# A change to a kernel

A Trainium2 kernel in Tile for eight cores. Each change is traced through the code before it is run; then its result is given, and at the end why.

## The inputs

From the reference program:

~~~python
kernel_name = 'mk_seq_postln_d1_jaxref_r8_1ad984'
~~~

The reference program's inputs, by name, type and shape, before any split over the cores:

~~~text
L0_attn_x: bfloat16 [8, 512, 256]
L0_attn_Wq: bfloat16 [256, 256]
L0_attn_Wk: bfloat16 [64, 256]
L0_attn_Wv: bfloat16 [64, 256]
L0_attn_Wo: bfloat16 [256, 256]
L0_ffn_w_gate: bfloat16 [256, 1024]
L0_ffn_w_up: bfloat16 [256, 1024]
L0_ffn_w_down: bfloat16 [1024, 256]
~~~

## The kernel

This version passes the check below.

~~~python
import numpy as np
import ml_dtypes
import concourse.bass as bass
import concourse.tile as tile
from concourse import mybir
BF = mybir.dt.bfloat16
F32 = mybir.dt.float32
A = mybir.AluOpType
F = mybir.ActivationFunctionType
SCALE = 8.0 ** -0.5
EPS = 1e-5
S, D, H, G = 512, 256, 32, 8
SETS = [(0, 0), (0, 1), (0, 2), (1, 0), (1, 1), (1, 2), (2, 0), (2, 1)]
BLOCKS = [(0, 128), (128, 128), (256, 128), (384, 128)]
def input_shard_spec():
    return {"L0_attn_x": (("core_a", "core_b", "hbm"), None, None)}
def _consts():
    ident = np.eye(128, dtype=np.float32)
    pq = np.zeros((128, 256), np.float32)
    for i in range(3):
        for r in range(4):
            for d in range(8):
                rho, col = 32 * i + 8 * r + d, 32 * r + 8 * i + d
                pq[rho, col] = 1.0
                e, sgn = (d - 4, 1.0) if d >= 4 else (d + 4, -1.0)
                pq[32 * i + 8 * r + e, 128 + col] = sgn
    pkv = np.zeros((128, 192), np.float32)
    for g in range(G):
        for d in range(8):
            c = 8 * g + d
            pkv[c, c] = 1.0
            e, sgn = (d - 4, 1.0) if d >= 4 else (d + 4, -1.0)
            pkv[8 * g + e, 64 + c] = sgn
            pkv[64 + c, 128 + c] = 1.0
    sel = np.zeros((128, 8, 128), np.float32)
    ones = np.zeros((128, 24), np.float32)
    par_of = (np.arange(128) // 32) % 2
    ones[:, 16] = par_of == 0
    ones[:, 17] = par_of == 1
    for s, (t, i) in enumerate(SETS):
        for r in range(4):
            for d in range(8):
                sel[8 * s + d, s, 32 * r + 8 * i + d] = 1.0
                sel[64 + 8 * s + d, s, 32 * r + 8 * i + d] = 1.0
            ones[32 * r + 24 + i, 2 * s + r % 2] = 1.0
            ones[32 * r + 27 + i, 2 * s + r % 2] = 1.0
    inv = 1.0 / 10000.0 ** (np.arange(0, 8, 2, dtype=np.float32) / 8)
    fr = np.einsum("i,j->ij", np.arange(S, dtype=np.float32), inv.astype(np.float32))
    emb = np.concatenate([fr, fr], -1)
    cos = np.tile(np.cos(emb).T, (16, 1))
    sin = np.tile(np.sin(emb).T, (16, 1))
    kcs = np.concatenate([cos[:64], sin[64:]], 0)
    return ident, pq, pkv, ones, cos, sin, kcs, sel
def kernel(tc, ins, outs):
    nc = tc.nc
    out = outs[0]
    x = ins["L0_attn_x"]
    ident, pq, pkv, ones, cos, sin, kcs, sel = _consts()
    bf = ml_dtypes.bfloat16
    cat = lambda *ps: np.ascontiguousarray(np.concatenate(ps, 1))
    c_a = nc.inline_tensor(cat(ident, pkv).astype(bf), name="c_a")
    c_b = nc.inline_tensor(cat(kcs).astype(bf), name="c_b")
    c_c = nc.inline_tensor(cat(pq, cos[:, :128], sin[:, :128], sel[:, 0, :]).astype(bf), name="c_c")
    c_d = nc.inline_tensor(cat(cos[:, 128:], sin[:, 128:]).astype(bf), name="c_d")
    c_e = nc.inline_tensor(np.ascontiguousarray(sel[:, 1:].reshape(128, 896)).astype(bf), name="c_e")
    c_f = nc.inline_tensor(np.ascontiguousarray(ones), name="c_f")
    import contextlib
    with contextlib.ExitStack() as es:
        cp = es.enter_context(tc.tile_pool(name="const", bufs=1))
        wp = es.enter_context(tc.tile_pool(name="work", bufs=2))
        pp = es.enter_context(tc.tile_pool(name="probs", bufs=4))
        psS = es.enter_context(tc.tile_pool(name="psS", bufs=2, space=bass.MemoryType.PSUM))
        psM = es.enter_context(tc.tile_pool(name="psM", bufs=4, space=bass.MemoryType.PSUM))
        ms = contextlib.ExitStack()
        ms.enter_context(tc.manual_schedule(engines={mybir.EngineType.PE, mybir.EngineType.Activation, mybir.EngineType.DVE, mybir.EngineType.Pool}))
        ca = cp.tile([128, 320], BF, name="ca")
        kcst = cp.tile([128, S], BF, name="kcst")
        cc_ = cp.tile([128, 640], BF, name="cc_")
        trig = cp.tile([128, 2, 384], BF, name="trig")
        selt = cp.tile([128, 7, 128], BF, name="selt")
        onesf = cp.tile([128, 24], F32, name="onesf")
        xs = cp.tile([128, 4, D], BF, name="xs")
        wq = cp.tile([96, 3, D], BF, name="wq")
        wkv = cp.tile([128, D], BF, name="wkv")
        wo = cp.tile([128, 2, D], BF, name="wo")
        wg = cp.tile([128, 2, 1024], BF, name="wg")
        wu = cp.tile([128, 2, 1024], BF, name="wu")
        wd = cp.tile([128, 2, 4, D], BF, name="wd")
        xv = x[0, :, :].rearrange("(t p) d -> p t d", p=128)
        nc.scalar.dma_start(out=ca[:], in_=c_a[:, :])
        nc.sync.dma_start(out=wkv[:64, :], in_=ins["L0_attn_Wk"][:, :])
        nc.sync.dma_start(out=wkv[64:, :], in_=ins["L0_attn_Wv"][:, :])
        nc.scalar.dma_start(out=xs[:, 0:2, :], in_=xv[:, 0:2, :])
        nc.sync.dma_start(out=xs[:, 2:4, :], in_=xv[:, 2:4, :])
        nc.scalar.dma_start(out=kcst[:], in_=c_b[:, :])
        nc.sync.dma_start(out=wq[:, 0:2, :], in_=ins["L0_attn_Wq"][0:192, :].rearrange("(t p) d -> p t d", p=96))
        nc.sync.dma_start(out=cc_[:], in_=c_c[:, :])
        nc.sync.dma_start(out=onesf[:], in_=c_f[:, :])
        nc.sync.dma_start(out=wq[:64, 2, :], in_=ins["L0_attn_Wq"][192:256, :])
        nc.sync.dma_start(out=selt[:], in_=c_e[:, :].rearrange("p (a s) -> p a s", a=7))
        nc.sync.dma_start(out=trig[:], in_=c_d[:, :].rearrange("p (a s) -> p a s", a=2))
        nc.sync.dma_start(out=wo[:], in_=ins["L0_attn_Wo"][:, :].rearrange("(t p) d -> p t d", p=128))
        nc.sync.dma_start(out=wg[:], in_=ins["L0_ffn_w_gate"][:, :].rearrange("(t p) i -> p t i", p=128))
        nc.sync.dma_start(out=wu[:], in_=ins["L0_ffn_w_up"][:, :].rearrange("(t p) i -> p t i", p=128))
        nc.sync.dma_start(out=wd[:], in_=ins["L0_ffn_w_down"][:, :].rearrange("(h j r) n -> j h r n", h=2, r=4))
        idt = ca[:, 0:128]
        pkvt = ca[:, 128:320]
        pqt = cc_[:, 0:256]
        trig0 = cc_[:, 256:512].rearrange("p (a s) -> p a s", a=2)
        sel0 = cc_[:, 512:640]
        zero = cp.tile([128, 512], BF, name="zero")
        nc.vector.memset(zero[:], 0.0)
        mhalf = cp.tile([128, 1], F32, name="mhalf")
        nc.gpsimd.memset(mhalf[:], -0.5)
        id2 = cp.tile([128, 128], BF, name="id2")
        nc.gpsimd.tensor_scalar(id2[:], idt, 2.0, None, op0=A.mult)
        xT = cp.tile([128, 2, S], BF, name="xT")
        wqT = cp.tile([128, 3, 2, 256], BF, name="wqT")
        wkvT = cp.tile([128, 2, 192], BF, name="wkvT")
        woT = cp.tile([128, 2, D], BF, name="woT")
        QT = cp.tile([128, 3, S], BF, name="QT")
        KR = cp.tile([128, S], BF, name="KR")
        KF = cp.tile([128, 8, S], BF, name="KF")
        KP = [[cp.tile([128, S], BF, name="KP%d_%d" % (i, j)) for j in range(2)] for i in range(8)]
        V = cp.tile([128, 4, G, 9], BF, name="V")
        nc.gpsimd.memset(V[:, :, :, 8:9], 1.0)
        work = [0.0]
        def mm(o_, l_, r_, start, stop):
            nc.tensor.matmul(o_, l_, r_, start=start, stop=stop)
            n = 1
            for k in r_.shape[1:]:
                n *= k
            work[0] += n * l_.shape[0] / 128.0
        def tr(o_, i_, id_):
            nc.tensor.transpose(o_, i_, id_)
            work[0] += i_.shape[1] * i_.shape[0] / 128.0
        def warm(dst, n):
            nc.tensor.matmul(dst, zero[:, 0:128], zero[:, 0:n], start=True, stop=True)
            work[0] += n
        du = psM.tile([128, 512], F32, name="du", tag="om")
        for _ in range(6):
            warm(du[:], 512)
        pkw = psM.tile([128, 2, 192], F32, name="pkw", tag="om")
        for kt in range(2):
            mm(pkw[:, kt, :], wkv[:, kt * 128:(kt + 1) * 128], pkvt, True, True)
        nc.vector.tensor_copy(wkvT[:], pkw[:])
        pt = [psM.tile([128, 2, 256], BF, name="ptx", tag="om") for _ in range(2)]
        for hf in range(2):
            for tt in range(2):
                for kt in range(2):
                    tr(pt[hf][:, kt, tt * 128:(tt + 1) * 128], xs[:, 2 * hf + tt, kt * 128:(kt + 1) * 128], idt)
        nc.vector.tensor_copy(xT[:, :, 0:256], pt[0][:])
        nc.scalar.copy(xT[:, :, 256:512], pt[1][:])
        scA = psS.tile([128, 1024], F32, name="sc", tag="sc")
        scB = psS.tile([128, 1024], F32, name="sc", tag="sc")
        def wq_t(t, dst):
            n = 96 if t < 2 else 64
            for kt in range(2):
                mm(dst[:, kt * 256:(kt + 1) * 256], wq[:n, t, kt * 128:(kt + 1) * 128], pqt[:n, :], True, True)
        def q_mm(t, c0, cn, da, dr):
            for o_, lo in ((da, 0), (dr, 128)):
                for kt in range(2):
                    mm(o_, wqT[:, t, kt, lo:lo + 128], xT[:, kt, c0:c0 + cn], kt == 0, kt == 1)
        def q_rope(dst, pa, pr, shape, cos_, sin_):
            ta = wp.tile([128, 384], BF, name="ta")
            tb = wp.tile([128, 384], BF, name="tb")
            n = 1
            for k in shape:
                n *= k
            va, vb = ta[:, 0:n], tb[:, 0:n]
            if len(shape) == 2:
                va, vb = (v.rearrange("p (t q) -> p t q", t=shape[0]) for v in (va, vb))
            nc.vector.tensor_tensor(va, pa, cos_, op=A.mult)
            nc.vector.tensor_tensor(vb, pr, sin_, op=A.mult)
            nc.vector.tensor_tensor(dst, va, vb, op=A.add)
        pka = psM.tile([128, 512], F32, name="pka", tag="om")
        for hf in range(2):
            for kt in range(2):
                mm(pka[:, hf * 256:(hf + 1) * 256], wkvT[:, kt, 0:128], xT[:, kt, hf * 256:(hf + 1) * 256], kt == 0, kt == 1)
        for hf in range(2):
            cs = slice(hf * 256, (hf + 1) * 256)
            nc.vector.tensor_tensor(KR[:, cs], pka[:, cs], kcst[:, cs], op=A.mult)
        wq_t(0, scA[:, 0:512])
        nc.scalar.copy(wqT[:, 0].rearrange("p k c -> p (k c)"), scA[:, 0:512])
        wq_t(1, scA[:, 512:1024])
        nc.scalar.copy(wqT[:, 1].rearrange("p k c -> p (k c)"), scA[:, 512:1024])
        pk = psM.tile([128, 512], F32, name="pk", tag="om")
        mm(pk[:], sel0, KR[:], True, True)
        q_mm(0, 0, 128, scB[:, 0:128], scB[:, 128:256])
        wq_t(2, scB[:, 512:1024])
        nc.scalar.activation(KP[0][0][:], pk[:], F.Identity, scale=onesf[:, 16:17], bias=onesf[:, 0:1])
        q_rope(QT[:, 0, 0:128], scB[:, 0:128], scB[:, 128:256], (128,), trig0[:, 0, :], trig0[:, 1, :])
        nc.scalar.copy(wqT[:, 2].rearrange("p k c -> p (k c)"), scB[:, 512:1024])
        nc.vector.tensor_scalar(KP[0][1][:], pk[:], onesf[:, 17:18], onesf[:, 1:2], op0=A.mult, op1=A.add)
        def setup_rest():
            def kp_set(s, tag, engs):
                pk = psM.tile([128, 512], F32, name="pk", tag="om")
                mm(pk[:], selt[:, s - 1, :], KR[:], True, True)
                nc.vector.tensor_copy(KF[:, s, :], pk[:])
                for par in range(2):
                    engs[par].tensor_scalar(KP[s][par][:], KF[:, s, :], onesf[:, 16 + par:17 + par], onesf[:, 2 * s + par:2 * s + par + 1], op0=A.mult, op1=A.add)
            kp_set(1, "u", (nc.vector, nc.vector))
            pv = psM.tile([128, 4, 64], F32, name="pv", tag="om")
            for kt in range(4):
                for k2 in range(2):
                    mm(pv[:, kt, :], xT[:, k2, kt * 128:(kt + 1) * 128], wkvT[:, k2, 128:192], k2 == 0, k2 == 1)
            nc.vector.tensor_copy(V[:, :, :, 0:8], pv[:].rearrange("p k (g d) -> p k g d", g=G))
            yield
            kp_set(2, "om", (nc.vector, nc.gpsimd))
            yield
            kp_set(3, "om", (nc.gpsimd, nc.gpsimd))
            yield
            pa = psM.tile([128, 2, 128], F32, name="pa", tag="om")
            pr = psM.tile([128, 2, 128], F32, name="pr", tag="om")
            for t in (1, 2):
                q_mm(t, 0, 128, pa[:, t - 1, :], pr[:, t - 1, :])
            q_rope(QT[:, 1:3, 0:128], pa[:], pr[:], (2, 128), *(trig0[:, k:k + 1, :].to_broadcast([128, 2, 128]) for k in range(2)))
            yield
            tag = ["g", "u"]
            for step in (4, 5, "q0", 6, "q1", 7, "q2"):
                if isinstance(step, int):
                    kp_set(step, "om", (nc.gpsimd, nc.gpsimd))
                else:
                    t = int(step[1])
                    pa = psM.tile([128, 384], F32, name="pa", tag="om")
                    pr = psM.tile([128, 384], F32, name="pr", tag="om")
                    for o_, lo in ((pa, 0), (pr, 128)):
                        for kt in range(2):
                            mm(o_[:], wqT[:, t, kt, lo:lo + 128], xT[:, kt, 128:512], kt == 0, kt == 1)
                        if lo == 0:
                            yield
                    q_rope(QT[:, t, 128:512], pa[:], pr[:], (384,), trig[:, 0, :], trig[:, 1, :])
                yield
            woP = cp.tile([128, 2, 2, 128], BF, name="woP")
            for ot in range(2):
                nc.gpsimd.tensor_copy(woP[:, ot].rearrange("p j (h d) -> p j h d", d=8), wo[:, ot, :].rearrange("p (h j d) -> p j h d", j=2, d=8))
            yield
            pt = psM.tile([128, 2, D], BF, name="pto", tag="om")
            for kt in range(2):
                for ot in range(2):
                    tr(pt[:, kt, ot * 128:(ot + 1) * 128], woP[:, ot, kt, :], idt)
            nc.vector.tensor_copy(woT[:], pt[:])
        def scores_exp(b0, bn, heads, pad):
            sc = psS.tile([128, 1024], F32, name="sc", tag="sc")
            if pad > 0:
                warm(sc[:, 0:pad], pad)
            scv = sc[:].rearrange("p (b k j q) -> p b k j q", b=2, k=4, q=bn)
            for kt in range(4):
                for j in range(len(heads) // 2):
                    for b in range(2):
                        s, r = divmod(heads[j], 4)
                        p = 64 * b
                        mm(scv[:, b, kt, j, :], KP[s][r][p:p + 64, kt * 128:(kt + 1) * 128],
                           QT[p:p + 64, SETS[s][0], b0:b0 + bn], True, True)
            pr = pp.tile([128, 1024], BF, name="pr")
            nc.scalar.activation(pr[:], sc[:], F.Exp, scale=SCALE)
            return pr[:].rearrange("p (b k n) -> p b k n", b=2, k=4)
        def av(o, pr, heads, bn):
            for b in range(2):
                h = heads[0] + 2 * b
                for kt in range(4):
                    mm(o[:, h if bn == 128 else h // 2, :], pr[:, b, kt, :], V[:, kt, h // 4, :], kt == 0, kt == 3)
        def layernorm(dst, y, bn, eps):
            st = wp.tile([128, 6], F32, name="st")
            mv = wp.tile([128, 2], F32, name="mv")
            ve = wp.tile([128, 1], F32, name="ve")
            rs = wp.tile([128, 1], F32, name="rs")
            nc.vector.bn_stats(st[:bn, :], y)
            nc.vector.bn_aggr(mv[:bn, :], st[:bn, :])
            nc.vector.tensor_scalar(ve[:bn, :], mv[:bn, 1:2], eps, None, op0=A.add)
            nc.gpsimd.tensor_tensor(rs[:bn, :], ve[:bn, :], mhalf[:bn, :], op=A.pow)
            nc.vector.tensor_scalar(dst, y, mv[:bn, 0:1], rs[:bn, :], op0=A.subtract, op1=A.mult)
        ffn_done = [0]
        tail = [False]
        def post(bi, o):
            b0, bn = BLOCKS[bi]
            last = bi == len(BLOCKS) - 1
            def gap(n=1):
                for _ in range(n):
                    yield
            nh = H if bn == 128 else H // 2
            rd = wp.tile([128, H], F32, name="rd")
            on = wp.tile([128, 256], BF, name="on")
            nc.vector.reciprocal(rd[:, :nh], o[:, :, 8])
            if bn == 128:
                onv = on[:].rearrange("p (j h d) -> p h j d", j=2, d=8)
                ov = o[:].rearrange("p (h j) e -> p h j e", j=2)[:, :, :, 0:8]
                rv = rd[:].rearrange("p (h j) -> p h j", j=2).unsqueeze(3).to_broadcast([128, 16, 2, 8])
            else:
                onv = on[:, 0:128].rearrange("p (h d) -> p h d", d=8)
                ov = o[:, :, 0:8]
                rv = rd[:, :nh].unsqueeze(2).to_broadcast([128, nh, 8])
            nc.vector.tensor_tensor(onv, ov, rv, op=A.mult)
            yield from gap(3 if bn == 128 else 2)
            pt = psM.tile([128, 2, 128], BF, name="pt2", tag="om")
            if bn == 128:
                for j in range(2):
                    tr(pt[:, j, :], on[:, j * 128:(j + 1) * 128], idt)
            else:
                tr(pt[:, :, 0:64], on[:, 0:128], idt)
            oT = wp.tile([128, 2, 128], BF, name="oT")
            nc.vector.tensor_copy(oT[:, :, :bn], pt[:, :, :bn])
            yield from gap()
            pw = psM.tile([128, D], F32, name="pwo", tag="om")
            for kt in range(2):
                mm(pw[:bn, kt * 128:(kt + 1) * 128], xT[:, kt, b0:b0 + bn], idt, kt == 0, False)
            for kt in range(2):
                mm(pw[:bn, :], oT[:, kt, :bn], woT[:, kt, :], False, kt == 1)
            x1 = wp.tile([128, D], BF, name="x1", bufs=3)
            layernorm(x1[:bn, :], pw[:bn, :], bn, EPS)
            yield from gap(3)
            pt = psM.tile([128, 2, 128], BF, name="pt3", tag="om")
            for kt in range(2):
                tr(pt[:, kt, :bn], x1[:bn, kt * 128:(kt + 1) * 128], idt[:bn, :bn])
            x1T = wp.tile([128, 2, 128], BF, name="x1T")
            nc.vector.tensor_copy(x1T[:, :, :bn], pt[:, :, :bn])
            yield from gap()
            while ffn_done[0] < bi:
                yield
            if last:
                yield from ffn_last(b0, x1T)
                return
            hs = []
            for hf in range(2):
                pg = psM.tile([128, 512], F32, name="pg", tag="om")
                pgv = pg[:].rearrange("p (r q) -> p r q", r=4)
                for r0 in (0, 2):
                    gate_up(pgv, wg, [(hf, r0), (hf, r0 + 1)], r0, x1T, 0, 128)
                    yield
                th = wp.tile([128, 512], F32, name="th")
                nc.scalar.activation(th[:], pg[:], F.Tanh, scale=0.5)
                pu = psM.tile([128, 512], F32, name="pu", tag="om")
                puv = pu[:].rearrange("p (r q) -> p r q", r=4)
                gate_up(puv, wu, [(hf, 0), (hf, 1)], 0, x1T, 0, 128)
                yield
                gate_up(puv, wu, [(hf, 2), (hf, 3)], 2, x1T, 0, 128)
                g1 = wp.tile([128, 512], F32, name="g1")
                h = wp.tile([128, 512], F32, name="h")
                a = wp.tile([128, 512], F32, name="a")
                nc.vector.scalar_tensor_tensor(g1[:], th[:], 1.0, pg[:], op0=A.add, op1=A.mult)
                nc.vector.tensor_tensor(h[:], g1[:], pu[:], op=A.mult)
                nc.vector.tensor_scalar(a[:].bitcast(mybir.dt.int32), h[:].bitcast(mybir.dt.int32), 0x7FFFFFFF, None, op0=A.bitwise_and)
                if hf == 1:
                    ffn_done[0] += 1
                yield
                hs.append(sparsify(h, a, 1, 128, nc.gpsimd))
            yield from gap(1)
            pd = psM.tile([128, D], F32, name="pd", tag="om")
            for kt in range(2):
                mm(pd[:, kt * 128:(kt + 1) * 128], x1T[:, kt, :], id2[:], kt == 0, False)
            for hf in range(2):
                for r in range(4):
                    mm(pd[:], hs[hf][:, 0, r, :], wd[:, hf, r, :], False, hf == 1 and r == 3)
                    if r == 1:
                        yield
                if hf == 0:
                    yield from gap(3)
            finish(bi, pd, b0, 128)
            yield
        def gate_up(dst, w, tiles, k0, x1T, q0, qn):
            for k, (hf, r) in enumerate(tiles):
                for kt in range(2):
                    mm(dst[:, k0 + k, :], w[:, kt, bass.ds(hf * 512 + r, 128, step=4)], x1T[:, kt, q0:q0 + qn], kt == 0, kt == 1)
        def sparsify(h, a, g, n, eng):
            av_ = a[:].rearrange("p (g u v q) -> p g u v q", g=g, u=2, v=2)
            mx = wp.tile([128, 256], F32, name="mx")
            mn = wp.tile([128, 256], F32, name="mn")
            mxv, mnv = (t[:].rearrange("p (g u q) -> p g u q", g=g, u=2) for t in (mx, mn))
            nc.vector.tensor_tensor(mxv, av_[:, :, :, 0, :], av_[:, :, :, 1, :], op=A.max)
            nc.vector.tensor_tensor(mnv, av_[:, :, :, 0, :], av_[:, :, :, 1, :], op=A.min)
            lo = wp.tile([128, 128], F32, name="lo")
            hi = wp.tile([128, 128], F32, name="hi")
            th2 = wp.tile([128, 128], F32, name="th2")
            lov, hiv = (t[:].rearrange("p (g q) -> p g q", g=g) for t in (lo, hi))
            nc.vector.tensor_tensor(lov, mxv[:, :, 0], mxv[:, :, 1], op=A.min)
            nc.vector.tensor_tensor(hiv, mnv[:, :, 0], mnv[:, :, 1], op=A.max)
            nc.vector.tensor_tensor(th2[:], lo[:], hi[:], op=A.max)
            mk = wp.tile([128, g, 4, n], BF, name="mk", tag="mk")
            a4, h4 = (t[:].rearrange("p (g r q) -> p g r q", g=g, r=4) for t in (a, h))
            thb = th2[:].rearrange("p (g q) -> p g q", g=g).unsqueeze(2).to_broadcast([128, g, 4, n])
            nc.vector.tensor_tensor(mk[:], a4, thb, op=A.is_ge)
            hh = wp.tile([128, g, 4, n], BF, name="hh", tag="hh", bufs=3)
            if eng is None:
                for k in range(g):
                    nc.vector.tensor_tensor(hh[:, k], mk[:, k], h4[:, k], op=A.mult)
            else:
                eng.tensor_tensor(hh[:], mk[:], h4, op=A.mult)
            return hh
        def finish(i, pd, t0, n):
            ob = cp.tile([n, D], BF, name="ob%d" % i)
            layernorm(ob[:], pd[:n, :], n, 4 * EPS)
            ev = every[i]
            coll.remote_dma_broadcast_einops(ev[:], ob[:], remote_sem=coll.sems[i], repeat="R p f -> S p R f")
            coll.wait_inc(coll.sems[i], 16, acquire=[ev[:]])
            nc.sync.dma_start(out=out[:, t0:t0 + n, :].rearrange("r p f -> p r f"), in_=ev[:])
        def ffn_last(b0, x1T):
            hs = []
            for tk in range(2):
                q0 = 64 * tk
                gu = psS.tile([128, 2, 512], F32, name="gu", tag="sc")
                allt = [(hf, r) for hf in range(2) for r in range(4)]
                gate_up(gu[:, 0].rearrange("p (k q) -> p k q", k=8), wg, allt, 0, x1T, q0, 64)
                th = wp.tile([128, 512], F32, name="th")
                nc.scalar.activation(th[:], gu[:, 0], F.Silu)
                gate_up(gu[:, 1].rearrange("p (k q) -> p k q", k=8), wu, allt, 0, x1T, q0, 64)
                h = wp.tile([128, 512], F32, name="h")
                a = wp.tile([128, 512], F32, name="a")
                nc.vector.scalar_tensor_tensor(h[:], th[:], 2.0, gu[:, 1], op0=A.mult, op1=A.mult)
                nc.scalar.activation(a[:], h[:], F.Abs)
                hs.append((h, a))
                yield
            for tk in range(2):
                q0 = 64 * tk
                hh = sparsify(*hs[tk], 2, 64, None if tk else nc.gpsimd)
                pd = psM.tile([128, D], F32, name="pd", tag="om")
                for kt in range(2):
                    mm(pd[:64, kt * 128:(kt + 1) * 128], x1T[:, kt, q0:q0 + 64], id2[:], kt == 0, False)
                for hf in range(2):
                    for r in range(4):
                        mm(pd[:64, :], hh[:, hf, r, :], wd[:, hf, r, :], False, hf == 1 and r == 3)
                finish(3 + tk, pd, b0 + q0, 64)
                yield
        every = [cp.tile([n, 8, D], BF, name="every%d" % i) for i, n in enumerate((128, 128, 128, 64, 64))]
        coll = es.enter_context(tc.collective(replica_groups=[list(range(8))], shared_outs=[e[:] for e in every], sems=5))
        chunks = []
        for bi, (b0, bn) in enumerate(BLOCKS):
            if bn == 128:
                hl = [[4 * s + par, 4 * s + par + 2] for s in range(8) for par in range(2)]
            else:
                hl = [[4 * s + r for r in range(4)] for s in range(8)]
            for heads in hl:
                chunks.append((bi, b0, bn, heads, heads is hl[-1]))
        LAG = 2
        os_, prs = {}, {}
        active = [setup_rest()]
        def advance():
            for g in reversed(list(active)):
                if next(g, "end") == "end":
                    active.remove(g)
        def do_av(c):
            bi, b0, bn, heads, last = chunks[c]
            if bi not in os_:
                os_[bi] = psM.tile([128, H if bn == 128 else H // 2, 9], F32, name="o", tag="om")
            av(os_[bi], prs.pop(c), heads, bn)
            if last:
                active.append(post(bi, os_[bi]))
        for c, (bi, b0, bn, heads, last) in enumerate(chunks):
            pad = 0 if c == 0 else int(min(512, max(0, 950 - work[0])))
            work[0] = -pad
            prs[c] = scores_exp(b0, bn, heads, pad)
            if c >= LAG:
                do_av(c - LAG)
            advance()
        for c in range(len(chunks) - LAG, len(chunks)):
            do_av(c)
        ms.close()
        tail[0] = True
        while active:
            for g in reversed(list(active)):
                with tc.high_priority() if g is active[-1] else contextlib.nullcontext():
                    if next(g, "end") == "end":
                        active.remove(g)
~~~

## The check

Each version is built for the chip and then run in the instruction-level simulator with its race detector on. The run must end, and the outputs must be finite and agree with the reference within bounds. A version can fail by a data race, a semaphore race, a deadlock, NaN or inf, wrong values, a read of memory that it has not written, or a refusal by the build. The simulator fills memory that was never written with NaN and refuses most reads of bytes that still belong to an earlier tile. Tile gives a tile its slot at its first write; tiles of one tag take their slots in the order in which the code first writes them, while other ready work may be reordered; a deadlock over slots is found when the kernel is built.

## Change 1, to the kernel above

~~~diff
--- before.py
+++ after.py
@@ -11,6 +11,7 @@
 EPS = 1e-5
 S, D, H, G = 512, 256, 32, 8
 SETS = [(0, 0), (0, 1), (0, 2), (1, 0), (1, 1), (1, 2), (2, 0), (2, 1)]
+TAIL = [(1, 0), (1, 2), (1, 3), (1, 2), (1, 2), (1, 2), (1, 1)]
 BLOCKS = [(0, 128), (128, 128), (256, 128), (384, 128)]
 def input_shard_spec():
     return {"L0_attn_x": (("core_a", "core_b", "hbm"), None, None)}
@@ -231,14 +232,10 @@
                             yield
                     q_rope(QT[:, t, 128:512], pa[:], pr[:], (384,), trig[:, 0, :], trig[:, 1, :])
                 yield
-            woP = cp.tile([128, 2, 2, 128], BF, name="woP")
-            for ot in range(2):
-                nc.gpsimd.tensor_copy(woP[:, ot].rearrange("p j (h d) -> p j h d", d=8), wo[:, ot, :].rearrange("p (h j d) -> p j h d", j=2, d=8))
-            yield
             pt = psM.tile([128, 2, D], BF, name="pto", tag="om")
             for kt in range(2):
                 for ot in range(2):
-                    tr(pt[:, kt, ot * 128:(ot + 1) * 128], woP[:, ot, kt, :], idt)
+                    tr(pt[:, kt, ot * 128:(ot + 1) * 128], wo[:, ot, kt * 128:(kt + 1) * 128], idt)
             nc.vector.tensor_copy(woT[:], pt[:])
         def scores_exp(b0, bn, heads, pad):
             sc = psS.tile([128, 1024], F32, name="sc", tag="sc")
@@ -260,66 +257,77 @@
                 h = heads[0] + 2 * b
                 for kt in range(4):
                     mm(o[:, h if bn == 128 else h // 2, :], pr[:, b, kt, :], V[:, kt, h // 4, :], kt == 0, kt == 3)
-        def layernorm(dst, y, bn, eps):
+        def ln_stats(y, n, eps):
             st = wp.tile([128, 6], F32, name="st")
             mv = wp.tile([128, 2], F32, name="mv")
             ve = wp.tile([128, 1], F32, name="ve")
             rs = wp.tile([128, 1], F32, name="rs")
-            nc.vector.bn_stats(st[:bn, :], y)
-            nc.vector.bn_aggr(mv[:bn, :], st[:bn, :])
-            nc.vector.tensor_scalar(ve[:bn, :], mv[:bn, 1:2], eps, None, op0=A.add)
-            nc.gpsimd.tensor_tensor(rs[:bn, :], ve[:bn, :], mhalf[:bn, :], op=A.pow)
-            nc.vector.tensor_scalar(dst, y, mv[:bn, 0:1], rs[:bn, :], op0=A.subtract, op1=A.mult)
+            nc.vector.bn_stats(st[:n, :], y)
+            nc.vector.bn_aggr(mv[:n, :], st[:n, :])
+            nc.vector.tensor_scalar(ve[:n, :], mv[:n, 1:2], eps, None, op0=A.add)
+            nc.gpsimd.tensor_tensor(rs[:n, :], ve[:n, :], mhalf[:n, :], op=A.pow)
+            return mv, rs
+        def ln_apply(dst, y, n, mr):
+            nc.vector.tensor_scalar(dst, y, mr[0][:n, 0:1], mr[1][:n, :], op0=A.subtract, op1=A.mult)
         ffn_done = [0]
         tail = [False]
+        du_t = []
+        def warm_tail(n):
+            if not du_t:
+                du_t.append(psM.tile([128, 512], F32, name="dut", tag="om"))
+            for _ in range(n):
+                warm(du_t[0][:], 512)
         def post(bi, o):
-            b0, bn = BLOCKS[bi]
+            b0 = BLOCKS[bi][0]
             last = bi == len(BLOCKS) - 1
             def gap(n=1):
-                for _ in range(n):
-                    yield
-            nh = H if bn == 128 else H // 2
+                if not last:
+                    for _ in range(n):
+                        yield
             rd = wp.tile([128, H], F32, name="rd")
             on = wp.tile([128, 256], BF, name="on")
-            nc.vector.reciprocal(rd[:, :nh], o[:, :, 8])
-            if bn == 128:
-                onv = on[:].rearrange("p (j h d) -> p h j d", j=2, d=8)
-                ov = o[:].rearrange("p (h j) e -> p h j e", j=2)[:, :, :, 0:8]
-                rv = rd[:].rearrange("p (h j) -> p h j", j=2).unsqueeze(3).to_broadcast([128, 16, 2, 8])
+            nc.vector.reciprocal(rd[:], o[:, :, 8])
+            nc.vector.tensor_tensor(on[:].rearrange("p (h d) -> p h d", d=8), o[:, :, 0:8], rd[:].unsqueeze(2).to_broadcast([128, H, 8]), op=A.mult)
+            if last:
+                warm_tail(2)
+            yield
+            yield from gap()
+            pt = psM.tile([128, 2, 128], BF, name="pt2", tag="om")
+            for kt in range(2):
+                tr(pt[:, kt, :], on[:, kt * 128:(kt + 1) * 128], idt)
+            oT = wp.tile([128, 2, 128], BF, name="oT")
+            if last:
+                nc.scalar.copy(oT[:], pt[:])
             else:
-                onv = on[:, 0:128].rearrange("p (h d) -> p h d", d=8)
-                ov = o[:, :, 0:8]
-                rv = rd[:, :nh].unsqueeze(2).to_broadcast([128, nh, 8])
-            nc.vector.tensor_tensor(onv, ov, rv, op=A.mult)
-            yield from gap(3 if bn == 128 else 2)
-            pt = psM.tile([128, 2, 128], BF, name="pt2", tag="om")
-            if bn == 128:
-                for j in range(2):
-                    tr(pt[:, j, :], on[:, j * 128:(j + 1) * 128], idt)
-            else:
-                tr(pt[:, :, 0:64], on[:, 0:128], idt)
-            oT = wp.tile([128, 2, 128], BF, name="oT")
-            nc.vector.tensor_copy(oT[:, :, :bn], pt[:, :, :bn])
+                nc.vector.tensor_copy(oT[:], pt[:])
             yield from gap()
             pw = psM.tile([128, D], F32, name="pwo", tag="om")
             for kt in range(2):
-                mm(pw[:bn, kt * 128:(kt + 1) * 128], xT[:, kt, b0:b0 + bn], idt, kt == 0, False)
-            for kt in range(2):
-                mm(pw[:bn, :], oT[:, kt, :bn], woT[:, kt, :], False, kt == 1)
+                mm(pw[:, kt * 128:(kt + 1) * 128], xT[:, kt, b0:b0 + 128], idt, kt == 0, False)
+            if last:
+                warm_tail(1)
+            for kt in range(2):
+                mm(pw[:], oT[:, kt, :], woT[:, kt, :], False, kt == 1)
             x1 = wp.tile([128, D], BF, name="x1", bufs=3)
-            layernorm(x1[:bn, :], pw[:bn, :], bn, EPS)
-            yield from gap(3)
+            mr = ln_stats(pw[:], 128, EPS)
+            yield
+            ln_apply(x1[:], pw[:], 128, mr)
+            yield from gap(2)
             pt = psM.tile([128, 2, 128], BF, name="pt3", tag="om")
-            for kt in range(2):
-                tr(pt[:, kt, :bn], x1[:bn, kt * 128:(kt + 1) * 128], idt[:bn, :bn])
+            if last:
+                warm_tail(5)
+            for kt in range(2):
+                tr(pt[:, kt, :], x1[:, kt * 128:(kt + 1) * 128], idt)
             x1T = wp.tile([128, 2, 128], BF, name="x1T")
-            nc.vector.tensor_copy(x1T[:, :, :bn], pt[:, :, :bn])
-            yield from gap()
+            if last:
+                nc.scalar.copy(x1T[:], pt[:])
+                warm_tail(2)
+                yield from ffn_last(b0, x1T)
+                return
+            nc.vector.tensor_copy(x1T[:], pt[:])
+            yield
             while ffn_done[0] < bi:
                 yield
-            if last:
-                yield from ffn_last(b0, x1T)
-                return
             hs = []
             for hf in range(2):
                 pg = psM.tile([128, 512], F32, name="pg", tag="om")
@@ -343,8 +351,12 @@
                 if hf == 1:
                     ffn_done[0] += 1
                 yield
-                hs.append(sparsify(h, a, 1, 128, nc.gpsimd))
-            yield from gap(1)
+                hh = wp.tile([128, 1, 4, 128], BF, name="hh", tag="hh", bufs=3)
+                for _ in sparsify(hh, h, a, 1, 128, nc.gpsimd):
+                    if hf == 1 and tail[0]:
+                        yield
+                hs.append(hh)
+            yield
             pd = psM.tile([128, D], F32, name="pd", tag="om")
             for kt in range(2):
                 mm(pd[:, kt * 128:(kt + 1) * 128], x1T[:, kt, :], id2[:], kt == 0, False)
@@ -354,72 +366,93 @@
                     if r == 1:
                         yield
                 if hf == 0:
-                    yield from gap(3)
-            finish(bi, pd, b0, 128)
+                    yield from gap(3 if not tail[0] else 1)
+            ob = cp.tile([128, D], BF, name="ob%d" % bi)
+            mr = ln_stats(pd[:], 128, 4 * EPS)
+            yield
+            ln_apply(ob[:], pd[:], 128, mr)
+            yield
+            send(bi, ob, b0, 128)
             yield
         def gate_up(dst, w, tiles, k0, x1T, q0, qn):
             for k, (hf, r) in enumerate(tiles):
                 for kt in range(2):
                     mm(dst[:, k0 + k, :], w[:, kt, bass.ds(hf * 512 + r, 128, step=4)], x1T[:, kt, q0:q0 + qn], kt == 0, kt == 1)
-        def sparsify(h, a, g, n, eng):
+        def sparsify(hh, h, a, g, n, eng):
             av_ = a[:].rearrange("p (g u v q) -> p g u v q", g=g, u=2, v=2)
             mx = wp.tile([128, 256], F32, name="mx")
             mn = wp.tile([128, 256], F32, name="mn")
             mxv, mnv = (t[:].rearrange("p (g u q) -> p g u q", g=g, u=2) for t in (mx, mn))
-            nc.vector.tensor_tensor(mxv, av_[:, :, :, 0, :], av_[:, :, :, 1, :], op=A.max)
-            nc.vector.tensor_tensor(mnv, av_[:, :, :, 0, :], av_[:, :, :, 1, :], op=A.min)
             lo = wp.tile([128, 128], F32, name="lo")
             hi = wp.tile([128, 128], F32, name="hi")
             th2 = wp.tile([128, 128], F32, name="th2")
             lov, hiv = (t[:].rearrange("p (g q) -> p g q", g=g) for t in (lo, hi))
-            nc.vector.tensor_tensor(lov, mxv[:, :, 0], mxv[:, :, 1], op=A.min)
-            nc.vector.tensor_tensor(hiv, mnv[:, :, 0], mnv[:, :, 1], op=A.max)
-            nc.vector.tensor_tensor(th2[:], lo[:], hi[:], op=A.max)
             mk = wp.tile([128, g, 4, n], BF, name="mk", tag="mk")
             a4, h4 = (t[:].rearrange("p (g r q) -> p g r q", g=g, r=4) for t in (a, h))
             thb = th2[:].rearrange("p (g q) -> p g q", g=g).unsqueeze(2).to_broadcast([128, g, 4, n])
+            nc.vector.tensor_tensor(mxv, av_[:, :, :, 0, :], av_[:, :, :, 1, :], op=A.max)
+            yield
+            nc.vector.tensor_tensor(mnv, av_[:, :, :, 0, :], av_[:, :, :, 1, :], op=A.min)
+            yield
+            nc.vector.tensor_tensor(lov, mxv[:, :, 0], mxv[:, :, 1], op=A.min)
+            yield
+            nc.vector.tensor_tensor(hiv, mnv[:, :, 0], mnv[:, :, 1], op=A.max)
+            yield
+            nc.vector.tensor_tensor(th2[:], lo[:], hi[:], op=A.max)
+            yield
             nc.vector.tensor_tensor(mk[:], a4, thb, op=A.is_ge)
-            hh = wp.tile([128, g, 4, n], BF, name="hh", tag="hh", bufs=3)
+            yield
             if eng is None:
                 for k in range(g):
                     nc.vector.tensor_tensor(hh[:, k], mk[:, k], h4[:, k], op=A.mult)
             else:
                 eng.tensor_tensor(hh[:], mk[:], h4, op=A.mult)
-            return hh
-        def finish(i, pd, t0, n):
-            ob = cp.tile([n, D], BF, name="ob%d" % i)
-            layernorm(ob[:], pd[:n, :], n, 4 * EPS)
+        def send(i, ob, t0, n):
             ev = every[i]
             coll.remote_dma_broadcast_einops(ev[:], ob[:], remote_sem=coll.sems[i], repeat="R p f -> S p R f")
             coll.wait_inc(coll.sems[i], 16, acquire=[ev[:]])
             nc.sync.dma_start(out=out[:, t0:t0 + n, :].rearrange("r p f -> p r f"), in_=ev[:])
         def ffn_last(b0, x1T):
-            hs = []
+            allt = [(hf, r) for hf in range(2) for r in range(4)]
+            gus, ths, has = [], [], []
+            for tk in range(2):
+                gu = psS.tile([128, 2, 512], F32, name="gu", tag="sc")
+                th = wp.tile([128, 512], F32, name="th")
+                gate_up(gu[:, 0].rearrange("p (k q) -> p k q", k=8), wg, allt, 0, x1T, 64 * tk, 64)
+                nc.scalar.activation(th[:], gu[:, 0], F.Silu)
+                gate_up(gu[:, 1].rearrange("p (k q) -> p k q", k=8), wu, allt, 0, x1T, 64 * tk, 64)
+                gus.append(gu)
+                ths.append(th)
+            yield
+            for tk in range(2):
+                h = wp.tile([128, 512], F32, name="h")
+                a = wp.tile([128, 512], F32, name="a")
+                nc.vector.scalar_tensor_tensor(h[:], ths[tk][:], 2.0, gus[tk][:, 1], op0=A.mult, op1=A.mult)
+                nc.scalar.activation(a[:], h[:], F.Abs)
+                has.append((h, a))
+            yield
+            hhs, pds, mrs = [], [], []
             for tk in range(2):
                 q0 = 64 * tk
-                gu = psS.tile([128, 2, 512], F32, name="gu", tag="sc")
-                allt = [(hf, r) for hf in range(2) for r in range(4)]
-                gate_up(gu[:, 0].rearrange("p (k q) -> p k q", k=8), wg, allt, 0, x1T, q0, 64)
-                th = wp.tile([128, 512], F32, name="th")
-                nc.scalar.activation(th[:], gu[:, 0], F.Silu)
-                gate_up(gu[:, 1].rearrange("p (k q) -> p k q", k=8), wu, allt, 0, x1T, q0, 64)
-                h = wp.tile([128, 512], F32, name="h")
-                a = wp.tile([128, 512], F32, name="a")
-                nc.vector.scalar_tensor_tensor(h[:], th[:], 2.0, gu[:, 1], op0=A.mult, op1=A.mult)
-                nc.scalar.activation(a[:], h[:], F.Abs)
-                hs.append((h, a))
-                yield
-            for tk in range(2):
-                q0 = 64 * tk
-                hh = sparsify(*hs[tk], 2, 64, None if tk else nc.gpsimd)
+                hh = wp.tile([128, 2, 4, 64], BF, name="hh", tag="hh", bufs=3)
+                for _ in sparsify(hh, *has[tk], 2, 64, None if tk else nc.gpsimd):
+                    pass
+                if tk == 0:
+                    yield
                 pd = psM.tile([128, D], F32, name="pd", tag="om")
                 for kt in range(2):
                     mm(pd[:64, kt * 128:(kt + 1) * 128], x1T[:, kt, q0:q0 + 64], id2[:], kt == 0, False)
+                warm_tail(6 if tk == 0 else 1)
                 for hf in range(2):
                     for r in range(4):
                         mm(pd[:64, :], hh[:, hf, r, :], wd[:, hf, r, :], False, hf == 1 and r == 3)
-                finish(3 + tk, pd, b0 + q0, 64)
-                yield
+                pds.append(pd)
+            for tk in range(2):
+                ob = cp.tile([64, D], BF, name="ob%d" % (3 + tk))
+                mr = ln_stats(pds[tk][:64, :], 64, 4 * EPS)
+                ln_apply(ob[:], pds[tk][:64, :], 64, mr)
+                send(3 + tk, ob, b0 + 64 * tk, 64)
+            yield
         every = [cp.tile([n, 8, D], BF, name="every%d" % i) for i, n in enumerate((128, 128, 128, 64, 64))]
         coll = es.enter_context(tc.collective(replica_groups=[list(range(8))], shared_outs=[e[:] for e in every], sems=5))
         chunks = []
@@ -445,7 +478,7 @@
             if last:
                 active.append(post(bi, os_[bi]))
         for c, (bi, b0, bn, heads, last) in enumerate(chunks):
-            pad = 0 if c == 0 else int(min(512, max(0, 950 - work[0])))
+            pad = 0 if c == 0 else int(min(512, max(0, 1050 - work[0])))
             work[0] = -pad
             prs[c] = scores_exp(b0, bn, heads, pad)
             if c >= LAG:
@@ -453,10 +486,16 @@
             advance()
         for c in range(len(chunks) - LAG, len(chunks)):
             do_av(c)
+        tail[0] = True
+        p2, p3 = active[-2:]
+        def step(g, n=1):
+            for _ in range(n):
+                next(g, None)
+        assert len(active) == 2
+        for a_, b_ in TAIL:
+            step(p3, a_)
+            step(p2, b_)
+        for g in (p2, p3):
+            for _ in g:
+                pass
         ms.close()
-        tail[0] = True
-        while active:
-            for g in reversed(list(active)):
-                with tc.high_priority() if g is active[-1] else contextlib.nullcontext():
-                    if next(g, "end") == "end":
-                        active.remove(g)
~~~

### Trace

1. Hunks in order.
   - `TAIL` is new: seven pairs of step counts.
   - `setup_rest` drops `woP` and transposes `wo` directly.
   - `layernorm` splits into `ln_stats` and `ln_apply`, touching tags `st`, `mv`, `ve`, `rs`.
   - `warm_tail` adds PSUM tile `dut`, tag `om` (4 slots).
   - `post` changes to natural head order. Its last block has no gaps, ScalarE copies and warm matmuls.
   - `sparsify` becomes a generator with six yields, and `hh` is made by the caller (3 slots).
   - `finish` becomes `send`.
   - `ffn_last` runs both halves stage by stage, touching `sc`, `th`, `h`, `a`, `hh`, `om`.
   - The pad constant goes from 950 to 1050.
   - The tail is driven by `TAIL`, and `ms.close()` moves behind it.

2. `wo` layout. `on` is now viewed as `(h d)`, so column 8h+d holds head h. `tr(pt[:, kt, ...], wo[:, ot, kt*128:(kt+1)*128], idt)` puts input column kt*128+p on partition p. `oT[:, kt, :]` comes from the same columns of `on`, so the contraction pairs equal indices. The old j-permutation is dropped on both sides together. `woT` is written at the fifteenth call of `setup_rest`, at c=14; `post(0)` is only appended at c=17.

3. PSUM accumulation with warm matmuls inside `pw` and `pd`. Could `warm` clear another group's bits? Its start flag clears the bank that it writes, which is the one of `dut`. The Trainium skill's PSUM page limits the zero region to that bank, and two live tiles do not share a bank. In `pw` the first matmul starts and the kt=1 residual overwrites on clear bits. The values hold.

4. How far is `p2` when the loop ends? `post(2)` is appended at c=49 (chunk 47, LAG 2) and advanced at c=49..63, which is 15 calls. Call 1 ends after `on`; 2 is the gap; 3 writes `oT`; 4 does the statistics; 5 and 6 are apply and gaps; 7 writes `x1T`. For hf=0: 8 and 9 are `pg`, 10 is `th` and half of `pu`, 11 writes `g1`, `h`, `a`. Call 12 runs the hf=0 `sparsify` whole (`tail[0]` is False) and starts hf=1; 13, 14; then 15 writes the hf=1 `h` and `a`, increments `ffn_done` and yields. `ffn_done` was already 2 at c=47 (call 15 of `post(1)`), so the while loop costs nothing.
   `p2` therefore pauses just before its hf=1 `sparsify`. `post(1)` needs 25 calls from c=33 and ends at c=57, so `assert len(active) == 2` holds.

5. The tail order by hand, `p3` first in each pair:
   - (1,0): `p3` writes `rd`, `on`, and warms.
   - (1,2): `p3` does `pt2`, `oT`, `pw`, statistics; `p2` does `mx`, `mn`.
   - (1,3): `p3` does apply, `x1T`, and both `gu` and `th`; `p2` does `lo`, `hi`, `th2`.
   - (1,2): `p3` writes `h` and `a` for tk=0 and tk=1; then `p2` does `mk`, then the Pool multiply into `hh`.
   - (1,2): `p3` does the tk=0 `sparsify`; `p2` starts `pd` and finishes its hf=0 matmuls.
   - (1,2): `p3` does both `pd`, the tk=1 `sparsify`, statistics and sends; `p2` does the hf=1 matmuls and statistics.
   - (1,1): `p3` ends; `p2` applies. The drain then sends block 2.

6. Tag `om`. At the fullest point, the sixth pair, `dut`, the `pd` of `p2`, and two `pd` of `p3` are live: four of four. `o` is released by `on`, `pt2` by `oT`, `pw` by apply, `pt3` by `x1T`. All those readers come earlier in the code. Four slots suffice.

7. Tag `hh`, three slots: `p2` hf=0, `p2` hf=1, `p3` tk=0, then tk=1 as the fourth. Tk=1 is first written in the sixth pair. The last readers of `p2` hf=0 are the `pd` matmuls `wd[:, 0, r, :]` of the fifth pair, issued before. That slot frees.

8. Tag `h`, two slots (`wp` has `bufs=2`, and neither `h` names another tag or count). At the fourth pair:
   - slot X held `p2` hf=0, whose last reader (the Pool multiply of call 12) is long past;
   - slot Y holds `p2` hf=1, written in call 15 and still to be read by `eng.tensor_tensor(hh[:], mk[:], h4, op=A.mult)`.

   `p3` writes tk=0 into X by `nc.vector.scalar_tensor_tensor(h[:], ths[tk][:], 2.0, gus[tk][:, 1], ...)`. The tk=1 instruction on VectorE then needs Y. What releases Y? The Pool multiply of `p2`, which reads `mk`. And `mk` comes from `nc.vector.tensor_tensor(mk[:], a4, thb, op=A.is_ge)`, which `p2` issues after the `p3` step of the same pair, so behind the tk=1 write in VectorE's order.

   Does anything let `mk` pass? The `manual_schedule` block names DVE, PE, Activation and Pool, and `ms.close()` now stands after the whole tail, so VectorE keeps the written order here. VectorE's queue is also strict FIFO by the Trainium skill's TensorE page. The cycle is: `h` tk=1 waits for slot Y; slot Y waits for the Pool multiply; the multiply waits for `mk`; `mk` stands behind `h` tk=1. In the old code the tail lay after `ms.close()`, where ready work could be moved ahead.

9. Tag `a` at the same place. The third `a` is written by ScalarE (`F.Abs`) and waits for the `mk` of `p2`, its last reader. ScalarE alone would wait without a cycle, since `mk` is on VectorE; it only joins the cycle of step 8.

10. Remaining tags. `th`: the hf=1 `th` of `p2` is released by `g1` in call 15, so two slots serve tk=0 and tk=1. `mk`, `mx`, `mn`, `lo`, `hi`, `th2`: `p2` has one each, `p3` tk=0 the second, and tk=1 comes after both earlier uses. `mv`, `rs`: `p3` applies `x1` before any later statistics, and both `ob` halves run in sequence, so at most two are live. `sc`: two `gu` tiles follow the scores of chunks 62 and 63, which their Exp releases.

11. Sends. Blocks 3 and 4 go out before block 2, but each has its own `coll.sems[i]` and its own `every[i]`, and every core runs the same order. The engine that carries `wait_inc` is not shown; no cross-core cycle appears from the printed lines.

12. Weighing. Arithmetic, PSUM and sends close. The one finding is the third `h` of step 8, fixed by the written VectorE order and so present on every schedule that honours `manual_schedule`. The build's slot allocation should find it before anything runs. The remaining doubt is whether the manual block would permit `mk` to move ahead. The forecast is a deadlock over the slots of `h`.

Verdict before the run: it deadlocks (chance of passing: 20 in 100).

### Result

The version deadlocked.

~~~text
concourse.bass_interp.DeadlockException: Deadlock detected!
Tile h_2054 (needed by I-2056, InstTensorScalarPtr from kernel.py::430) is waiting for a slot of tag 'h' (without tag= or offset=, a tile's tag is its name) of pool 'work' (bufs=2); all of that tag's slots are held by h_1907, h_2050.
If the tiles on a line above must be live at the same time, raise bufs= for their tag or give some of them another tag.
Core 0, ins I-2057, InstActivation from kernel.py::431 deadlocked waiting for instruction I-2056, InstTensorScalarPtr from kernel.py::430 to complete in instruction I-2057
Core 0, ins I-2058, InstTensorTensor from kernel.py::403 deadlocked waiting for instruction I-2056, InstTensorScalarPtr from kernel.py::430 to start in instruction I-2058
Core 0, ins I-2059, InstTensorTensor from kernel.py::409 deadlocked waiting for instruction I-2058, InstTensorTensor from kernel.py::403 to complete in instruction I-2059
Core 0, ins I-2067, InstTensorTensor from kernel.py::393 deadlocked waiting for instruction I-2058, InstTensorTensor from kernel.py::403 to start in instruction I-2067
Core 0, ins I-2068, InstTensorTensor from kernel.py::395 deadlocked waiting for instruction I-2067, InstTensorTensor from kernel.py::393 to start in instruction I-2068
Core 0, ins I-2069, InstTensorTensor from kernel.py::397 deadlocked waiting for instruction I-2067, InstTensorTensor from kernel.py::393 to complete in instruction I-2069
Core 0, ins I-2069, InstTensorTensor from kernel.py::397 deadlocked waiting for instruction I-2068, InstTensorTensor from kernel.py::395 to start in instruction I-2069
Core 0, ins I-2070, InstTensorTensor from kernel.py::399 deadlocked waiting for instruction I-2068, InstTensorTensor from kernel.py::395 to complete in instruction I-2070
Core 0, ins I-2070, InstTensorTensor from kernel.py::399 deadlocked waiting for instruction I-2069, InstTensorTensor from kernel.py::397 to start in instruction I-2070
Core 0, ins I-2071, InstTensorTensor from concourse/ker
~~~

## Trying a fix

Step 8 found it. h_2054 is the tk=1 `h` of line 430; h_1907 is likely slot Y, h_2050 likely tk=0. I-2058 (403) is `mk`, I-2059 (409) the Pool multiply. Three `h` are live, so both `h` calls need bufs=3, which keeps the order of TAIL.

~~~diff
--- before.py
+++ after.py
@@ -344,5 +344,5 @@
                 gate_up(puv, wu, [(hf, 2), (hf, 3)], 2, x1T, 0, 128)
                 g1 = wp.tile([128, 512], F32, name="g1")
-                h = wp.tile([128, 512], F32, name="h")
+                h = wp.tile([128, 512], F32, name="h", bufs=3)
                 a = wp.tile([128, 512], F32, name="a")
                 nc.vector.scalar_tensor_tensor(g1[:], th[:], 1.0, pg[:], op0=A.add, op1=A.mult)
@@ -426,5 +426,5 @@
             yield
             for tk in range(2):
-                h = wp.tile([128, 512], F32, name="h")
+                h = wp.tile([128, 512], F32, name="h", bufs=3)
                 a = wp.tile([128, 512], F32, name="a")
                 nc.vector.scalar_tensor_tensor(h[:], ths[tk][:], 2.0, gus[tk][:, 1], op0=A.mult, op1=A.mult)
~~~

The tk=1 `h` gets a third slot, so `mk` follows it on VectorE and the Pool multiply can run. The third `a` waits on ScalarE for that `mk`, without a cycle. The cost is 2 KiB per partition; the printed tiles total about 130 KiB. Tag `om` peaks at four of four and `hh` frees before its fourth tile. The remaining risk is a second fault in the tail, such as the order of sends. Chance of passing: 86 in 100.

The patched version passed the check.

The pass confirms the slot fault of tag `h` and shows no second fault in the tail. The patched version was not run on a chip. The patch cures the fault: the tk=1 `h` finds a free slot while the other two are held, and the order of `TAIL` stays. It gives up 2 KiB per partition. Tag `a` has the same three tiles in two slots; its third tile only waits, so a third slot there is optional. The message does not print the lines of h_1907 and h_2050; which tiles they are is inferred from the issue order of steps 4 and 5.

## Why change 1 failed

The rule is that a tile's first write waits until a slot of its tag is free, and tag `h` took `bufs=2` from pool `work`. That wait turns into a circle when, in the written order of a manual schedule, the freeing reader depends on work behind the waiting write on one engine.

Before the change `p3` went through eight gap yields before `ffn_last`, so `p2` issued its `mk` and multiply earlier. The tail also lay after `ms.close()`, outside the manual order.

On a chip. The build stops while the instructions are being ordered, so no program exists and nothing reaches a chip.

The trace in hindsight. The forecast was right, by the real cause. Step 8 decided it, on the call counts of steps 4 and 5, which recount correctly.

The doubt in step 12, whether the manual block would let `mk` move ahead, is settled by the deadlock: the written order of VectorE was kept. Step 11 left open which engine carries `wait_inc`. By default `wait_inc` executes nothing and holds no engine; later accesses to the acquired buffers wait. The patched version leaves the slot counts of `om` and `hh` from steps 6 and 7 unchanged, and passes. It also leaves `a` at two slots, which bears out step 9: that wait makes no circle of its own.

To carry over. When two generators are interleaved by hand inside a manual schedule, count for each shared tag the tiles live at once in issue order. Where the count exceeds `bufs`, check whether the reader that frees a slot stands behind the waiting write on the same engine, directly or through other engines.
